# A change to a kernel

A Trainium2 kernel in raw Bass. Each change is traced through the code before it is run; then its result is given, and at the end why.

## The inputs

The reference program's inputs, by name, type and shape:

~~~text
L0_attn_x: float32 [4, 512, 256]
L0_attn_wq: float32 [256, 256]
L0_attn_bq: float32 [256]
L0_attn_wk: float32 [256, 256]
L0_attn_bk: float32 [256]
L0_attn_wv: float32 [256, 256]
L0_attn_bv: float32 [256]
L0_attn_wg: float32 [256, 256]
L0_attn_bg: float32 [256]
L0_attn_wo: float32 [256, 256]
L0_attn_bo: float32 [256]
L0_attn_gn_w: float32 [256]
L0_attn_gn_b: float32 [256]
L0_attn_gamma: float32 [16]
L0_ffn_gate_kernel: float32 [256, 8]
L0_ffn_w0_kernel: float32 [8, 256, 512]
L0_ffn_w1_kernel: float32 [8, 256, 512]
L0_ffn_wo_kernel: float32 [8, 512, 256]
L0_c: float32 [4, 256]
L0_wmod: float32 [256, 1536]
~~~

## The kernel

This version passes the check below. Parts that the changes do not touch are left out, as marked.

~~~python
from contextlib import ExitStack
import concourse.bass as bass
from concourse import mybir
F32 = mybir.dt.float32
F32R = mybir.dt.float32r
I32 = mybir.dt.int32
U32 = mybir.dt.uint32
ALU = mybir.AluOpType
ACT = mybir.ActivationFunctionType
AX = mybir.AxisListType
P = 128
B, S, D = 4, 512, 256
H, DH = 16, 16
FT = D // P
HPT = H // FT
NC = S // P
NTOK = B * S
E, F = 8, 512
KF = F // P
TOPK = 2
# ... lines 21 to 25 left out
N_TILES = (NTOK * TOPK + E * (P - 1)) // P
# ... lines 27 to 57 left out
class Ring:
    def __init__(self, items, banks, full, drained):
        self.place = {(b, n): i for i, (b, n, _) in enumerate(items)}
        self.who = [w for _, _, w in items]
        self.banks, self.full, self.drained = banks, full, drained
    def bank(self, b, name):
        return self.banks[self.place[b, name] % len(self.banks)]
    def filled(self, b, name):
        return self.place[b, name] + 1
    def drain_of(self, i):
        w = self.who[i]
        return self.drained[w], self.who[:i + 1].count(w)
    def drains(self, b, name):
        return self.drain_of(self.place[b, name])
# ... lines 72 to 74 left out
def adaln_block(nc, x, wq, bq, wk, bk, wv, bv, wg, bg, wo, bo, gn_w, gn_b, gamma,
                gate_k, w0, w1, wo_e, c, wmod, out):
    ctx = ExitStack()
    with ctx:
        offset = {}
        def sb(name, shape, dt=F32):
            offset[name] = nc.sbuf_base
            return ctx.enter_context(nc.sbuf_tensor(name, shape, dt))
# ... lines 83 to 88 left out
        xs = sb("xs", [P, B * NC, D])
        wq_s, wk_s, wv_s, wg_s, wo_s = (sb(n, [P, FT, D]) for n in ("wq_s", "wk_s", "wv_s", "wg_s", "wo_s"))
# ... lines 91 to 98 stand in the diff
        hmask = sb("hmask", [P, HPT])
        par, bqp, blk32 = sb("par", [P, 2]), sb("bqp", [P, 2, FT]), sb("blk32", [P, 2 * DH])
# ... lines 101 to 114 left out
        hT = sb("hT", [P, FT, S])
        parts = sb("parts", [P, FT, S])
# ... lines 117 to 119 left out
        kT, qd = sb("kT", [P, FT, S]), sb("qd", [P, FT, S])
        qeo = sb("qeo", [P, FT, NCH, 2, CH])
        vx = sb("vx", [P, NC, 2 * D])
        kd = xn
        z = sb("z", [P, FT, S])
# ... lines 125 to 131 stand in the diff
            sb("gt", [P, FT]), sb("gB", [P, FT]))
        st2, mv2 = sb("st2", [P, NC, 6]), sb("mv2", [P, NC, 2])
# ... lines 134 to 142 left out
        c_s, c_t = kT[0:B, 0, 0:D], kT[0:B, 1, 0:D]
# ... lines 144 to 146 left out
        vd, vt, pk = sb("vd", [P, NC]), sb("vt", [P, NC]), sb("pk", [P, 2, NC])
# ... lines 148 to 153 left out
        ecol_i, ecol, tile_i, tile_f = (sb("ecol_i", [E, 1], I32), sb("ecol", [E, 1]),
                                        sb("tile_i", [E, N_TILES], I32), sb("tile_f", [E, N_TILES]))
        ge, ine, row0 = (tile_i[:, :].bitcast(F32), sb("ine", [E, N_TILES])[:, :], sb("row0", [E, N_TILES])[:, :])
        tab = sb("tab", [E, 2, N_TILES])
        tabi = [sb(f"tabi{u}", [1, 2, N_TILES], I32) for u in range(2)]
# ... lines 159 to 170 left out
        eth, ein = ([smf[:, v, u * F:(u + 1) * F] for u in range(2)] for v in range(2))
# ... lines 172 to 176 left out
        ps = [ctx.enter_context(nc.psum_tensor(f"ps{i}", [P, 512], F32)) for i in range(8)]
        ret = [ps[0], ps[1]]
        up_ps = [[ps[2], ps[3]], [ps[0], ps[1]]]
        down_ps = ps[6][:, 0:D]
        front = Ring(front_items(), ps[2:6], sem("front_full"), {"act": sem("front_act"), "dve": sem("front_dve")})
        tail = Ring(tail_items(), ps[6:8], sem("tail_full"), {"act": sem("tail_act"), "dve": sem("tail_dve")})
        def sems(names):
            return [sem(n) for n in names.split()]
        c_in, wmod_in, bq_in, small_in, w_in, wo_in, we_in, gb_rows = sems(
            "c_in wmod_in bq_in small_in w_in wo_in we_in gb_rows")
        ga_in, sbcb_in = sems("ga_in0 ga_in1"), sem("sbcb_in")
        x_in = sems("x_in0 x_in1 x_in2 x_in3")
# ... lines 189 to 201 stand in the diff
        x2_out, x2_last, shift2, h2n_ready, h2m_ready, h2_ready, row_ready = sems(
            "x2_out x2_last shift2 h2n_ready h2m_ready h2_ready row_ready")
        vd_ready, vt_ready, msk_ready, idx_ready, scattered = sems(
            "vd_ready vt_ready msk_ready idx_ready scattered")
# ... lines 206 to 213 stand in the diff
        SCATTERS = 16 * TOPK * NC
        def row_loads(i, s):
# ... lines 216 to 219 left out
        def run_steps(eng, step, first=0):
            loops = (N_TILES - 1 - EARLY) // 4
# ... lines 222 to 228 left out
            for i in range(EARLY + 4 * loops, N_TILES + 2):
# ... lines 230 to 253 left out
        def wait(eng, pair):
            if pair is not None:
                eng.wait_ge(pair[0], pair[1])
        def settle(eng, pairs, passed):
            for s, v in pairs:
                eng.wait_ge(s, v)
            eng.sem_inc(passed, 1)
# ... lines 261 to 264 left out
        def _(sp):
# ... lines 266 to 271 left out
            sp.dma_start(c_s, c).then_inc(c_in, 16)
# ... lines 273 to 280 left out
            sp.wait_ge(modrow_ready, 1)
# ... lines 282 to 292 left out
            def store_x(b, done_sem):
                wait(sp, tail.drains(b, "wo23"))
# ... lines 295 to 317 left out
            def load_rows(i, s):
                r = sp.value_load(table(i)[0:1, 0, bass.ds(i, 1)], min_val=0, max_val=PAD_ROW)
                sp.wait_ge(row_used, i + 1)
# ... lines 321 to 352 left out
            sp.wait_ge(added, 16 * N_TILES)
        @block.gpsimd
        def _(pool):
# ... lines 356 to 378 left out
            g.iota(tile_i[:, :], [[1, N_TILES]], base=0, channel_multiplier=0).then_inc(const_ready, 1)
# ... lines 380 to 393 left out
            def group_power(b):
                wait(pool, tail.drains(b, "gn"))
                g.tensor_tensor(grs[:, :], gve[:, :], mhalf[:, 0:FT], ALU.pow).then_inc(grstd, 1)
            def decay_q(b, ft):
                if b == 0 and ft == 0:
                    pool.wait_ge(setup_done, 1)
                pool.wait_ge(qt_ready, FT * b + ft + 1)
                g.tensor_tensor(qd[:, ft, :].rearrange("p (c n) -> p c n", c=NCH),
                                qT[:, ft, :].rearrange("p (c n) -> p c n", c=NCH),
                                qdec[:, ft, 0:CH].unsqueeze(1).broadcast_to([P, NCH, CH]),
                                ALU.mult).then_inc(qd_ready, 1)
            def modulate(b):
# ... lines 406 to 411 left out
                g.tensor_tensor(hv, hv, sbcb[:, 0:D].unsqueeze(1).broadcast_to([P, NC, D]),
                                ALU.add).then_inc(h2_ready, 1)
# ... lines 414 to 419 left out
            def add_bias(b):
# ... lines 421 to 424 left out
                pool.wait_ge(xn_ready, NC * b + NC)
                pool.wait_ge(bog_ready, b + 1)
                g.tensor_tensor(xb, xb, bog.broadcast_to([P, NC, D]), ALU.add).then_inc(x1_ready, 1)
# ... lines 428 to 435 left out
            pool.sem_inc(added_ok, 4)
# ... lines 437 to 464 left out
            def add_rows(i, s, first=False):
                if not first:
                    pool.wait_ge(added, 16 * i)
                    pool.sem_inc(added_ok, 1)
                settle(pool, [(y_done, i + 3)], pool_passed)
                g.indirect_dma_start(out, bass.IndirectOffsetOnAxis(
                    ap=meta[s % 4][:, TOK - D:TOK - D + 1].bitcast(I32), axis=0), ey[s % 2], None,
                    compute_op=ALU.add).then_inc(added, 16)
                if not (isinstance(i, int) and not EARLY <= i + 3 < N_TILES):
# ... lines 474 to 488 left out
            loops = (N_TILES - 3 - EARLY) // 4
# ... lines 490 to 492 left out
            for i in range(EARLY + 4 * loops, N_TILES):
                add_rows(i, i)
        @block.scalar
# ... lines 496 to 502 stand in the diff
            act.dma_start(bv_bc[:, :], bv.partition_broadcast(P)).then_inc(small_in, 16)
            act.dma_start(bo_bc[:, :], bo.partition_broadcast(P)).then_inc(small_in, 16)
            act.dma_start(gam_bc[:, :], gamma.partition_broadcast(P)).then_inc(small_in, 16)
            for ft in range(FT):
                act.dma_start(gcol[:, ft:ft + 1], gamma[ft * HPT:(ft + 1) * HPT].unsqueeze(1).unsqueeze(2)
                              .broadcast_to([HPT, DH, 1])).then_inc(small_in, 16)
            def normed(b):
# ... lines 510 to 512 left out
                for t in range(NC):
                    i = NC * b + t
                    a.activation(xn[:, t, :], tile_of_x(i), ACT.Identity, scale=rs1[:, i:i + 1],
                                 bias=nmr1[:, i:i + 1]).then_inc(xn_ready, 1)
            def features(b):
                for ft in range(FT):
                    act.wait_ge(front.full, front.filled(b, f"hT{ft}"))
                    a.activation(hT[:, ft, :], front.bank(b, f"hT{ft}")[:, :], ACT.Identity,
                                 scale=ca1T[:, ft, b:b + 1], bias=saT[:, ft, b:b + 1])\
                        .then_inc(front.drained["act"], 1)
            def queries(b):
                for ft in range(FT):
                    act.wait_ge(front.full, front.filled(b, f"q{ft}"))
                    src = front.bank(b, f"q{ft}")[:, :]
                    a.activation(qT[:, ft, :], src, ACT.Identity, bias=bq_s[:, ft:ft + 1]).then_inc(qt_ready, 1)
                    for q in range(2):
                        last = a.activation(qeo[:, ft, :, q, :], src.rearrange("p (c n) -> p c n", c=NCH),
                                            ACT.Identity, scale=par[:, q:q + 1], bias=bqp[:, q, ft:ft + 1])
                    last.then_inc(front.drained["act"], 1)
            def keys(b, ft):
                act.wait_ge(front.full, front.filled(b, f"k{ft}"))
                a.activation(kT[:, ft, :], front.bank(b, f"k{ft}")[:, :], ACT.Identity,
# ... lines 535 to 546 stand in the diff
                    for r in range(2):
                        a.activation(ro[:, ft, :].rearrange("p (t r n) -> p t r n", r=2, n=CH)[:, :, r, :],
                                     ret_of(r, ft), ACT.Identity, scale=gA[:, ft:ft + 1],
                                     bias=gB[:, ft:ft + 1]).then_inc(ro_ready, 1)
            def h2_features(b, tiles=range(FT)):
                for ft in tiles:
                    act.wait_ge(tail.full, tail.filled(b, f"h2T{ft}"))
                    a.activation(h2T[b][:, ft, :], tail_bank(b, f"h2T{ft}")[:, :], ACT.Identity,
                                 scale=cb1T[:, ft, b:b + 1], bias=sbT[:, ft, b:b + 1]).then_inc(tail.drained["act"], 1)
            def second_normed(b):
# ... lines 557 to 559 left out
                for t in range(NC):
                    a.activation(h2[:, t, 0:D], tile_of_x(NC * b + t), ACT.Identity, scale=rs2[:, t:t + 1],
                                 bias=nmr2[:, t:t + 1]).then_inc(h2n_ready, 1)
            def top_tanh(b):
                act.wait_ge(vd_ready, b + 1)
                a.activation(vt[:, :], vd[:, :], ACT.Tanh, scale=0.5).then_inc(vt_ready, 1)
            normed(0)
            act.wait_ge(modT_ready, 2)
            features(0)
            act.wait_ge(par_ready, 3)
            for b in range(B):
                p, final = b - 1, b == B - 1
# ... lines 572 to 579 stand in the diff
                keys(b, 1)
                if p >= 0:
                    second_normed(p)
# ... lines 583 to 586 left out
                if p >= 0:
                    if p == 0:
                        act.wait_ge(mod2_ready, 2)
# ... lines 590 to 596 left out
            act.sem_inc(it_act, 1)
            def turn_back(i, s):
# ... lines 599 to 608 stand in the diff
                    act.wait_ge(we_in, 16 * 3 * E)
                e = act.value_load(table(i)[0:1, 1, bass.ds(i, 1)], min_val=0, max_val=E - 1)
                if not (isinstance(i, int) and i == EARLY):
                    settle(act, [((up0_full, up1_full)[which], i)], act_passed)
                a.copy(w_hi[which], expert_up(e, which)).then_inc(w_hi_ready[which], 1)
            def act_step(i, s, between=None):
                if not (isinstance(i, int) and not 0 <= i - 1 < N_TILES):
                    turn_back(i - 1, s - 1)
# ... lines 617 to 623 stand in the diff
            act_step(0, 0)
            group_normed(b)
# ... lines 626 to 633 left out
        def _(dve):
            v = nc.vector
            class Chain:
                def __init__(self, s):
                    self.s, self.k = s, 0
                def inc(self, ins):
                    ins.then_inc(self.s, 1)
                    self.k += 1
                def wait(self):
                    dve.wait_ge(self.s, self.k)
                def link(self, ins):
                    self.inc(ins)
                    self.wait()
            setup, ln1, fr, tl, tb = (Chain(s) for s in (setup_chain, ln1_chain, front_chain, tail_chain, table_chain))
            setup.inc(v.memset(ones[:, :], 1.0))
            setup.inc(v.memset(siluT[:, :, :], 0.0))
            setup.inc(v.memset(zeros, 0.0))
# ... lines 651 to 660 stand in the diff
            def norm_moments(chain, st, mv, ve, nm, ready):
                chain.wait()
                for t in range(NC):
                    chain.inc(v.bn_aggr(mv[:, t, :], st[:, t, :]))
                chain.wait()
                v.tensor_scalar(nm, mv[:, :, 0], -1.0, None, ALU.mult).then_inc(ready, 1)
                v.tensor_scalar(ve, mv[:, :, 1], EPS, None, ALU.add).then_inc(ready, 1)
            def first_stats(b):
                dve.wait_ge(x_in[b], 16)
                for t in range(NC):
                    ln1.inc(v.bn_stats(st1[:, t, :], tile_of_x(b * NC + t)))
# ... lines 672 to 674 left out
            dve.wait_ge(setup_pe, 2)
            mod_ps = ps[5][:, 0:4 * FT * B].rearrange("p (u k b) -> p u k b", u=4, b=B)
            v.tensor_copy(saT, mod_ps[:, 0, :, :]).then_inc(modT_ready, 1)
            v.tensor_scalar(ca1T, mod_ps[:, 1, :, :], 1.0, None, ALU.add).then_inc(modT_ready, 1)
            dve.wait_ge(bq_in, 16)
            dve.wait_ge(const_ready, CONSTS)
            v.tensor_reduce(par[:, :], hmask[:, :].rearrange("p (j q) -> p q j", q=2), AX.X, ALU.add)\
                .then_inc(par_ready, 1)
            dve.wait_ge(par_ready, 1)
            for q in range(2):
                v.tensor_scalar(bqp[:, q, :], bq_s[:, :], par[:, q:q + 1], None, ALU.mult).then_inc(par_ready, 1)
            dve.wait_ge(setup_pe, 3)
            v.tensor_copy(sbT, mod_ps[:, 2, :, :]).then_inc(mod2_ready, 1)
            v.tensor_scalar(cb1T, mod_ps[:, 3, :, :], 1.0, None, ALU.add).then_inc(mod2_ready, 1)
# ... lines 689 to 692 left out
            setup.link(v.tensor_scalar(mmag, mmag, 0.25, None, ALU.max))
            setup.inc(v.tensor_scalar(modrow[64:96, :], modrow[64:96, :], 1.0, None, ALU.add))
            for p0 in (0, 96):
                last = v.scalar_tensor_tensor(out=modrow[p0:p0 + 32, :], in0=msgn[p0:p0 + 32, :], scalar=-1.0,
                                              in1=mmag[p0:p0 + 32, :], op0=ALU.add, op1=ALU.mult)
                setup.inc(last)
            setup.wait()
            v.tensor_copy(gve[:, :], ones[:, 0:FT]).then_inc(modrow_ready, 1)
            dve.wait_ge(small_in, SMALL)
            setup.link(v.tensor_tensor(idch, ident[:, 0:CH], ident[:, CH:2 * CH], ALU.add))
            for h in range(H):
                ft, j, q = h // HPT, h % HPT // 2, h % 2
                setup.inc(v.tensor_tensor_scan(dmask[:, j, ft, q, :], gam_bc[:, h:h + 1].to_broadcast([P, CH]),
                                               idch, 0.0, ALU.mult, ALU.add))
            for ft in range(FT):
                setup.inc(v.memset(qdec[:, ft, 0:1], 1.0))
                setup.inc(v.tensor_tensor_scan(qdec[:, ft, 1:CH + 1], gcol[:, ft:ft + 1].to_broadcast([P, CH]),
                                               zeros, 1.0, ALU.mult, ALU.add))
            setup.inc(v.memset(gch[:, :, :, 0:1], 0.0))
            setup.wait()
            for ft in range(FT):
                setup.inc(v.tensor_copy(gch[:, ft, :, 1:NCH - 1],
                                        qdec[:, ft, CH:CH + 1].unsqueeze(2).broadcast_to([P, 2 * DH, NCH - 2])))
                setup.inc(v.tensor_tensor(kdec[:, ft * HPT:(ft + 1) * HPT].rearrange("p (j q) -> p j q", q=2),
                                          dmask[:, :, ft, :, CH - 1],
                                          gam_bc[:, ft * HPT:(ft + 1) * HPT].rearrange("p (j q) -> p j q", q=2),
                                          ALU.mult))
# ... lines 720 to 726 stand in the diff
            setup.inc(v.tensor_copy(tile_f[:, :], tile_i[:, :]))
            setup.wait()
            dve.sem_inc(setup_done, 1)
            def rows_v(b, n, t0):
                dve.wait_ge(front.full, front.filled(b, n))
                for t in range(2):
                    ins = v.tensor_tensor(heads(vx[:, t0 + t, :], H // 2),
                                          front.bank(b, n)[:, t * D:(t + 1) * D]
                                          .rearrange("p (j q d) -> p j q d", q=2, d=DH),
                                          bv_bc[:, :].rearrange("p (j q d) -> p j q d", q=2, d=DH), ALU.add)
                    if t:
                        ins.then_inc(front.drained["dve"], 1)
                    else:
                        fr.inc(ins)
            def rows_k(b):
                for n, c0 in (("kd01", 0), ("kd23", 2)):
                    dve.wait_ge(front.full, front.filled(b, n))
                    v.tensor_tensor(kd[:, c0:c0 + 2, :].rearrange("p c (h d) -> p c h d", d=DH),
                                    front.bank(b, n)[:, :].rearrange("p (c h d) -> p c h d", c=2, d=DH),
                                    kdec[:, :].unsqueeze(1).unsqueeze(3).broadcast_to([P, 2, H, DH]),
                                    ALU.mult).then_inc(front.drained["dve"], 1)
            def states(b):
                dve.wait_ge(qd_ready, FT * b + FT)
                for r, n in enumerate(("stE", "stO")):
                    dve.wait_ge(tail.full, tail.filled(b, n))
                    for ft in range(FT):
                        src = tail.bank(b, n)[:, ft * NC * 2 * DH:(ft + 1) * NC * 2 * DH]\
                            .rearrange("p (t d) -> p t d", t=NC)
                        m = NC - r
                        ins = v.tensor_tensor(stm[:, ft, :, r:NCH - 1:2].rearrange("p d t -> p t d"), src[:, 0:m, :],
                                              blk32[:, :].unsqueeze(1).broadcast_to([P, m, 2 * DH]), ALU.mult)
                        if ft:
                            ins.then_inc(tail.drained["dve"], 1)
                        else:
                            ins.then_inc(st_masked, 1)
                wait(dve, tail.drains(b, "stO"))
# ... lines 763 to 775 stand in the diff
                    v.tensor_tensor(sm[:, u, j, :, :, :, :].rearrange("p t f q n -> p t (f q n)"),
                                    front.bank(b, n)[:, :].rearrange("p (t m) -> p t m", t=2),
                                    dmask[:, j, :, :, :].rearrange("p f q n -> p (f q n)").unsqueeze(1)
                                    .broadcast_to([P, 2, FT * 2 * CH]),
                                    ALU.mult).then_inc(front.drained["dve"], 1)
            def group_stats(b):
                dve.wait_ge(pv_done, SETS * b + SETS)
                for ft in range(FT):
                    for r in range(2):
                        tl.inc(v.bn_stats(gst[:, ft, r, :], ret[r][:, ft * NC * CH:(ft + 1) * NC * CH]))
                tl.wait()
                tl.inc(v.bn_aggr(gmv[:, 0, :], gst[:, 0, :, :]))
                v.bn_aggr(gmv[:, 1, :], gst[:, 1, :, :]).then_inc(gn_stat, 1)
            def group_center(b):
                dve.wait_ge(gn_full, b + 1)
                gb_ = tail.bank(b, "gn")
                tl.link(v.tensor_copy(gav[:, :, :], gb_[:, 0:2 * FT].rearrange("p (k m) -> p k m", k=FT)))
                tl.link(v.tensor_tensor(gd[:, :], gmv[:, :, 0], gav[:, :, 0], ALU.subtract))
                v.tensor_tensor(gd2[:, :], gd[:, :], gd[:, :], ALU.mult).then_inc(gn_dev, 1)
            def group_variance(b):
                dve.wait_ge(tail.full, tail.filled(b, "gn"))
                v.scalar_tensor_tensor(out=gve[:, :], in0=tail.bank(b, "gn")[:, 8:8 + FT], scalar=EPS,
# ... lines 798 to 809 stand in the diff
                                    z[:, ft, :],
                                    ALU.mult).then_inc(prod_ready, 1)
            def attention_out(b):
                dve.wait_ge(x1_ready, b + 1)
                for n, t0 in (("wo01", 0), ("wo23", 2)):
                    dve.wait_ge(tail.full, tail.filled(b, n))
                    att = tail.bank(b, n)[:, :].rearrange("p (t d) -> p t d", t=2)
                    xv = xs[:, NC * b + t0:NC * b + t0 + 2, :]
                    v.tensor_tensor(xv, xv, att, ALU.add).then_inc(tail.drained["dve"], 1)
                    wait(dve, tail.drains(b, n))
                    for t in range(t0, t0 + 2):
                        tl.inc(v.bn_stats(st2[:, t, :], tile_of_x(NC * b + t)))
                norm_moments(tl, st2, mv2, ve2[:, :], nm2[:, :], ve2_ready)
            def take_logits(b):
                dve.wait_ge(tail.full, tail.filled(b, "logits"))
                v.tensor_copy(lg[:, :, :], tail_bank(b, "logits")[:, 0:NC * E].rearrange("p (t e) -> p t e", e=E))\
                    .then_inc(tail.drained["dve"], 1)
            def choose_top(b):
                wait(dve, tail.drains(b, "logits"))
                for t in range(NC):
                    tl.inc(v.max(mx[:, t, :], lg[:, t, :]))
                tl.wait()
                v.tensor_tensor(vd[:, :], mx[:, :, 0], mx[:, :, 1], ALU.subtract).then_inc(vd_ready, 1)
            def choose_places(b):
                for t in range(NC):
                    tl.inc(v.max_index(ix[:, t, :], mx[:, t, :], lg[:, t, :]))
                tl.wait()
                tl.link(v.tensor_copy(ixf[:, :, :], ix[:, :, 0:TOPK]))
                for k in range(TOPK):
                    tl.inc(v.tensor_tensor(oh[:, k, :, :], erow[:, :].unsqueeze(1).broadcast_to([P, NC, E]),
                                           ixf[:, :, k:k + 1].broadcast_to([P, NC, E]), ALU.is_equal))
                tl.wait()
                v.tensor_tensor(msk[:, :, :], oh[:, 0, :, :], oh[:, 1, :, :], ALU.add).then_inc(msk_ready, 1)
            def choose_weights(b):
# ... lines 844 to 851 stand in the diff
                                           pk[:, k, :].unsqueeze(2).broadcast_to([P, NC, E]), ALU.mult))
                tl.wait()
                v.tensor_tensor(h2[:, :, COMB:COMB + E], cmb[:, 0, :, :], cmb[:, 1, :, :],
                                ALU.add).then_inc(row_ready, 1)
            def places(b):
                dve.wait_ge(tail.full, tail.filled(b, "rank"))
                rk = tail_bank(b, "rank")
                for t in range(NC):
                    tl.link(v.tensor_tensor(carry[:, t + 1, :], carry[:, t, :],
                                            rk[:, 64 + E * t:64 + E * t + E], ALU.add))
                v.tensor_tensor(pos[:, :, :], rk[:, 0:NC * E].rearrange("p (t e) -> p t e", e=E),
                                carry[:, 0:NC, :], ALU.add).then_inc(tail.drained["dve"], 1)
            def rows_of_tokens(b):
                wait(dve, tail.drains(b, "rank"))
                dve.wait_ge(row_ready, b + 1)
                tl.link(v.tensor_tensor(pos[:, :, :], pos[:, :, :], ebase[:, :].unsqueeze(1).broadcast_to([P, NC, E]), ALU.add))
                for k in range(TOPK):
                    tl.inc(v.tensor_tensor(posk[:, k, :, :], oh[:, k, :, :], pos[:, :, :], ALU.mult))
                tl.wait()
                tl.link(v.tensor_reduce(posf[:, :, :], posk[:, :, :, :], AX.X, ALU.add))
                v.tensor_copy(idx[:, :, :], posf[:, :, :]).then_inc(idx_ready, 1)
                tl.link(v.tensor_copy(carry[:, 0, :], carry[:, NC, :]))
            def tiles_of_experts(rnd):
                if rnd:
                    tb.link(v.tensor_tensor(padr[:, :], carry[0:1, 0, :], ebase[0:1, :], ALU.add))
# ... lines 877 to 887 left out
            def tiles_before(rnd):
# ... lines 889 to 892 left out
                else:
                    ins.then_inc(tail.drained["dve"], 1)
                    wait(dve, tail.drains(B - 1, "counts"))
# ... lines 896 to 898 left out
            def tile_columns(rnd):
# ... lines 900 to 904 left out
                else:
                    ins.then_inc(tail.drained["dve"], 1)
                    wait(dve, tail.drains(B - 1, "firsts"))
# ... lines 908 to 922 left out
            def table_rows(rnd):
# ... lines 924 to 928 left out
                v.tensor_scalar(tabi[rnd][:, 0, lo:hi], src[0:1, 128 + lo:128 + hi], float(PAD_ROW), None,
                                ALU.add).then_inc(tab_ready, 1)
# ... lines 931 to 933 left out
                else:
                    ins.then_inc(tail.drained["dve"], 1)
                    wait(dve, tail.drains(B - 1, "fold"))
                    dve.sem_inc(tab_ready, 1)
                dve.wait_ge(tab_ready, 2 * rnd + 2)
            for b in range(B):
# ... lines 940 to 962 left out
                states(b)
                if last:
# ... lines 965 to 976 stand in the diff
                if p >= 0:
                    take_logits(p)
# ... lines 979 to 981 left out
            def take_rows(i, s):
                dve.wait_ge(rt_full, i + 1)
                turned = ps[4][:, 0:D].rearrange("p (k n) -> p k n", k=FT)
                if early(i):
                    v.tensor_copy(rT[s % 2], turned).then_inc(rt_dve, 1)
                else:
                    v.tensor_copy(rT_hi[s % 2], turned).then_inc(rt_hi, 1)
                    dve.wait_ge(rt_hi, i + (1 - EARLY))
# ... lines 990 to 1002 stand in the diff
                e = dve.value_load(table(i)[0:1, 1, bass.ds(i, 1)], min_val=0, max_val=E - 1)
                dve.wait_ge(dn_full, i + 3)
                dve.wait_ge(added_ok, i + 3)
                v.scalar_tensor_tensor(out=ey[s % 2], in0=down_ps,
                                       scalar=meta[s % 4][:, bass.ds(e, 1)], in1=meta[s % 4][:, GB - D:META],
                                       op0=ALU.mult, op1=ALU.mult).then_inc(y_done, 1)
# ... lines 1009 to 1013 left out
            def dve_step(i, s, hidden_made=False):
                const = isinstance(i, int)
                if not hidden_made and not (const and not 0 <= i - 1 < N_TILES):
                    hidden(i - 1, s - 1)
                if not (const and not 0 <= i - 2 < N_TILES):
# ... lines 1019 to 1046 stand in the diff
                dve_step(i, i, hidden_made=i == 2)
                if i == 3:
                    take_logits(b)
# ... lines 1050 to 1060 left out
                elif i == 7:
                    table_rows(1)
            run_steps(dve, dve_step, first=8)
# ... lines 1064 to 1075 stand in the diff
                    for k in range(FT):
                        last = mm(ps[5][:, (u * FT + m) * B:(u * FT + m + 1) * B],
                                  wmod_s[:, k, at * D + m * P:at * D + (m + 1) * P], siluT[:, k, 0:B],
# ... lines 1079 to 1081 left out
            mod_columns(1, 1).then_inc(setup_pe, 1)
            pe.wait_ge(modT_ready, 2)
            def turn_x(b):
                for ft in range(FT):
                    n = f"hT{ft}"
                    if ft == 0:
                        pe.wait_ge(xn_ready, NC * b + NC)
                    wait(pe, front.free(b, n))
                    for t in range(NC):
                        last = tr(front.bank(b, n)[:, t * P:(t + 1) * P], xn[:, t, ft * P:(ft + 1) * P], ident[:, :])
                    last.then_inc(front.full, 1)
            def project(b, w, s, ft):
                n = f"{w}{ft}"
                wait(pe, front.free(b, n))
                for k in range(FT):
                    last = mm(front.bank(b, n)[:, :], s[:, k, ft * P:(ft + 1) * P], hT[:, k, :],
                              start=k == 0, stop=k == FT - 1)
                last.then_inc(front.full, 1)
            def rows_k(b):
                wait(pe, front.drains(b, "k1"))
# ... lines 1102 to 1115 left out
            def state_parts(b):
                wait(pe, front.drains(b, "kd23"))
                wait(pe, front.drains(b, "v23"))
# ... lines 1119 to 1146 left out
            def from_states(b):
                pe.wait_ge(qd_ready, FT * b + FT)
# ... lines 1149 to 1158 left out
            def values(b, u):
                wait(pe, front.drains(b, f"s{u}{PAIRS - 1}"))
# ... lines 1161 to 1201 left out
            def router(b):
                wait(pe, tail_free(b, "logits"))
                wait(pe, tail.drains(b, "h2T1"))
# ... lines 1205 to 1242 left out
            def turn_rows(i, s):
                pe.wait_ge(row_in[s % 2], 16 * row_loads(i, s))
                if not (isinstance(i, int) and i < 1):
                    pe.wait_ge(rt_dve, i)
                for k in range(FT):
                    last = tr(ps[4][:, k * P:(k + 1) * P], rows[s % 2][:, k * P:(k + 1) * P], ident[:, :])
                last.then_inc(rt_full, 1)
# ... lines 1250 to 1256 left out
            mod_columns(3, 4).then_inc(setup_pe, 1)
            pe.wait_ge(w_in, 16 * 4)
            for b in range(B):
                p, final = b - 1, b == B - 1
                wait(pe, front.drains(b, "hT1"))
                project(b, "q", wq_s, 0)
                if b == 0:
                    pe.wait_ge(mod2_ready, 2)
# ... lines 1265 to 1281 left out
                if b == 0:
                    pe.wait_ge(setup_done, 1)
# ... lines 1284 to 1302 left out
                else:
                    pe.wait_ge(tab_ready, 2)
                    wait(pe, front.drains(b, f"s1{PAIRS - 1}"))
# ... lines 1306 to 1309 left out
            def up_early(i, s, e, which, done):
                for k in range(FT):
                    last = mm(up_ps[s % 2][which][:, :], rT[s % 2][:, k, :],
                              weights(e, (which * FT + k) * F, F), start=k == 0, stop=k == FT - 1)
                last.then_inc(done, 1)
            def up(i, s, which, done):
                dst = up_ps[s % 2][which][:, :]
# ... lines 1317 to 1321 left out
                for k in range(FT):
                    last = mm(dst, rT_hi[s % 2][:, k, :], w_lo[which][:, k * F:(k + 1) * F],
# ... lines 1324 to 1330 stand in the diff
                last.then_inc(it_full, 1)
            def down(i, s):
                e = pe.value_load(table(i)[0:1, 1, bass.ds(i, 1)], min_val=0, max_val=E - 1)
                pe.wait_ge(it_act, i + 2)
                pe.wait_ge(y_done, i + 2)
# ... lines 1336 to 1338 left out
                last.then_inc(dn_full, 1)
# ... lines 1340 to 1344 left out
            def pe_step(i, s, between=None, before_second=None, before_down=None):
                e = None
                const = isinstance(i, int)
                here = not (const and i >= N_TILES)
                before = not (const and not 0 <= i - 1 < N_TILES)
                if here:
# ... lines 1351 to 1357 stand in the diff
                if before:
                    turn_hidden(i - 1, s - 1)
                if not (const and i + 1 >= N_TILES):
# ... lines 1361 to 1363 left out
                if here:
                    upward(i, s, e, 1, up1_full)
# ... lines 1366 to 1371 left out
            pe.sem_inc(it_full, 2)
            pe.sem_inc(dn_full, 2)
# ... lines 1374 to 1378 left out
            def banks_drained():
                wait(pe, front.drains(b, "g1"))
            pe_step(1, 1, between=banks_drained, before_down=lambda: wait(pe, tail.drains(b, "wo23")))
# ... lines 1382 to 1407 left out
~~~

## The check

Each version is built for the chip and then run in the instruction-level simulator with its race detector on. The run must end, and the outputs must be finite and agree with the reference within bounds. A version can fail by a data race, a semaphore race, a deadlock, NaN or inf, wrong values, a read of memory that it has not written, or a refusal by the build. The simulator fills memory that was never written with NaN and refuses most reads of bytes that still belong to an earlier tile.

## Change 1, to the kernel above

~~~diff
--- before.py
+++ after.py
@@ -91,8 +91,8 @@
         gate_s = sb("gate_s", [P, FT, E])
         we = sb("we", [P, E, WE])
         wmod_s = we[:, E - 1, :].rearrange("p (k n) -> p k n", k=FT)
-        bq_s, bk_s, bg_s, bgh_s, gnw_s, gnb_s, gcol = (
-            sb(n, [P, FT]) for n in ("bq_s", "bk_s", "bg_s", "bgh_s", "gnw_s", "gnb_s", "gcol"))
+        bq_s, bk_s, bg_s, gnw_s, gnb_s, gcol = (
+            sb(n, [P, FT]) for n in ("bq_s", "bk_s", "bg_s", "gnw_s", "gnb_s", "gcol"))
         bv_bc, bo_bc = sb("bv_bc", [P, D]), sb("bo_bc", [P, D])
         gam_bc = sb("gam_bc", [P, H])
         ident, tri, ones, blkavg = (sb(n, [P, P]) for n in ("ident", "tri", "ones", "blkavg"))
@@ -125,7 +125,6 @@
         sm = sb("sm", [P, SETS, PAIRS, 2, FT, 2, CH])
         smf = sm[:, :, :, :, :, :, :].rearrange("p u j t f q n -> p u (j t f q n)")
         ro = smf[:, 0, FT * S:2 * FT * S].rearrange("p (f n) -> p f n", f=FT)
-        th = smf[:, 1, 0:FT * S].rearrange("p (f n) -> p f n", f=FT)
         gst, gmv, gav, gd, gd2, gve, grs, gA, gt, gB = (
             sb("gst", [P, FT, 2, 6]), sb("gmv", [P, FT, 2]), sb("gav", [P, FT, 2]), sb("gd", [P, FT]),
             sb("gd2", [P, FT]), sb("gve", [P, FT]), sb("grs", [P, FT]), sb("gA", [P, FT]),
@@ -189,13 +188,13 @@
         const_zero, const_ready, tmpl_ready, dve_const = sems("const_zero const_ready tmpl_ready dve_const")
         setup_chain, ln1_chain, front_chain, tail_chain, table_chain = sems(
             "setup_chain ln1_chain front_chain tail_chain table_chain")
-        tanh_c, silu_ready, setup_pe, modT_ready, modrow_ready, bgh_ready, setup_done, par_ready, mod2_ready = sems(
-            "tanh_c silu_ready setup_pe modT_ready modrow_ready bgh_ready setup_done par_ready mod2_ready")
+        silu_c, silu_ready, setup_pe, modT_ready, modrow_ready, setup_done, par_ready, mod2_ready = sems(
+            "silu_c silu_ready setup_pe modT_ready modrow_ready setup_done par_ready mod2_ready")
         gb_out, gsc_out, tmpl_out, tmpl_zero = sems("gb_out gsc_out tmpl_out tmpl_zero")
         wob_ready, bog_ready, x1_ready = sems("wob_ready bog_ready x1_ready")
         ve1_ready, rstd1, shift1, ve2_ready, rstd2, grstd = sems("ve1_ready rstd1 shift1 ve2_ready rstd2 grstd")
-        xn_ready, qt_ready, qd_ready, z_ready, z_done = sems(
-            "xn_ready qt_ready qd_ready z_ready z_done")
+        xn_ready, qt_ready, qd_ready = sems(
+            "xn_ready qt_ready qd_ready")
         pv_done, st_masked, state_ready = sems("pv_done st_masked state_ready")
         gn_stat, gn_full, gn_dev, gn_ab, ro_ready, prod_ready = sems(
             "gn_stat gn_full gn_dev gn_ab ro_ready prod_ready")
@@ -206,8 +205,8 @@
         pad_ready, pad_early, pad_out, tls_ready, table_pe, tab_ready = sems(
             "pad_ready pad_early pad_out tls_ready table_pe tab_ready")
         row_in = sems("row_in0 row_in1")
-        rt_full, rt_dve, row_used, up0_full, up1_full, th_done, in_done, it_full, it_act, dn_full, y_done = sems(
-            "rt_full rt_dve row_used up0_full up1_full th_done in_done it_full it_act dn_full y_done")
+        rt_full, rt_dve, row_used, up0_full, up1_full, silu_done, in_done, it_full, it_act, dn_full, y_done = sems(
+            "rt_full rt_dve row_used up0_full up1_full silu_done in_done it_full it_act dn_full y_done")
         added, added_ok, pool_passed, act_passed = sems("added added_ok pool_passed act_passed")
         rt_hi, w_hi_ready, w_lo_ready = sem("rt_hi"), sems("w0_hi_ready w1_hi_ready"), sems("w0_lo_ready w1_lo_ready")
         SMALL, CONSTS = 16 * 9, 12
@@ -496,7 +495,7 @@
         def _(act):
             a = nc.scalar
             act.wait_ge(c_in, 16)
-            a.activation(c_t, c_s, ACT.Tanh, scale=0.5).then_inc(tanh_c, 1)
+            a.activation(c_t, c_s, ACT.Silu).then_inc(silu_c, 1)
             act.dma_start(bq_s[:, :], col(bq)).then_inc(bq_in, 16)
             for s, v in ((bk_s, bk), (bg_s, bg), (gnw_s, gn_w), (gnb_s, gn_b)):
                 act.dma_start(s[:, :], col(v)).then_inc(small_in, 16)
@@ -535,12 +534,8 @@
                              bias=bk_s[:, ft:ft + 1]).then_inc(front.drained["act"], 1)
             def gate(b, ft):
                 act.wait_ge(front.full, front.filled(b, f"g{ft}"))
-                a.activation(z[:, ft, :], front.bank(b, f"g{ft}")[:, :], ACT.Identity,
-                             bias=bg_s[:, ft:ft + 1]).then_inc(z_ready, 1)
-                a.activation(th[:, ft, :], front.bank(b, f"g{ft}")[:, :], ACT.Tanh, scale=0.5,
-                             bias=bgh_s[:, ft:ft + 1]).then_inc(z_ready, 1)
-                act.wait_ge(z_ready, 2 * (FT * b + ft + 1))
-                act.sem_inc(front.drained["act"], 1)
+                a.activation(z[:, ft, :], front.bank(b, f"g{ft}")[:, :], ACT.Silu,
+                             bias=bg_s[:, ft:ft + 1]).then_inc(front.drained["act"], 1)
             def group_normed(b):
                 act.wait_ge(gn_ab, b + 1)
                 for ft in range(FT):
@@ -572,8 +567,6 @@
                 queries(b)
                 if b == 0:
                     act.wait_ge(small_in, SMALL)
-                    a.mul(bgh_s[:, :], bg_s[:, :], 0.5).then_inc(bgh_ready, 1)
-                    act.wait_ge(bgh_ready, 1)
                 keys(b, 0)
                 if p >= 0:
                     group_normed(p)
@@ -599,10 +592,10 @@
                 act.wait_ge(it_full, i + 3)
                 act.wait_ge(dn_full, i + 1)
                 a.copy(eit[s % 2], ps[5][:, :].rearrange("p (k n) -> p k n", k=KF)).then_inc(it_act, 1)
-            def tanh_part(i, s):
+            def silu_part(i, s):
                 act.wait_ge(up0_full, i + 1)
-                act.wait_ge(in_done, 2 * i + 2)
-                a.activation(eth[s % 2], up_ps[s % 2][0][:, :], ACT.Tanh, scale=0.5).then_inc(th_done, 1)
+                act.wait_ge(in_done, i + 1)
+                a.activation(eth[s % 2], up_ps[s % 2][0][:, :], ACT.Silu).then_inc(silu_done, 1)
             def weights_hi(i, s, which):
                 if isinstance(i, int) and i == EARLY:
                     act.wait_ge(tab_ready, 4)
@@ -617,7 +610,7 @@
                 if between is not None:
                     between()
                 if not (isinstance(i, int) and i >= N_TILES):
-                    tanh_part(i, s)
+                    silu_part(i, s)
                 if not (isinstance(i, int) and not EARLY <= i + 1 < N_TILES):
                     for which in range(2):
                         weights_hi(i + 1, s + 1, which)
@@ -651,10 +644,6 @@
             setup.inc(v.memset(vx[:, :, :], 0.0))
             setup.inc(v.memset(carry[:, 0, :], 0.0))
             setup.inc(v.memset(h2[:, :, COMB:GB], 0.0))
-            dve.wait_ge(tanh_c, 1)
-            setup.link(v.scalar_tensor_tensor(out=c_t, in0=c_t, scalar=1.0, in1=c_s,
-                                              op0=ALU.add, op1=ALU.mult))
-            v.tensor_scalar(c_t, c_t, 0.5, None, ALU.mult).then_inc(silu_ready, 1)
             dve.wait_ge(setup_pe, 1)
             v.tensor_copy(siluT[:, :, 0:B], ps[4][:, 0:FT * B].rearrange("p (k b) -> p k b", k=FT))\
                 .then_inc(silu_ready, 1)
@@ -720,7 +709,6 @@
             setup.inc(v.tensor_copy(blk32[:, :].rearrange("p (q d) -> p q d", q=2),
                                     par[:, :].unsqueeze(2).broadcast_to([P, 2, DH])))
             setup.inc(v.tensor_scalar(blkavg[:, :], blkavg[:, :], 1.0 / DH, None, ALU.mult))
-            setup.inc(v.tensor_scalar(gnb_s[:, :], gnb_s[:, :], 0.5, None, ALU.mult))
             setup.inc(v.tensor_copy(erow[:, :], erow_i[:, :]))
             setup.inc(v.tensor_copy(ebase[:, :], ebase_i[:, :]))
             setup.inc(v.tensor_copy(ecol[:, :], ecol_i[:, :]))
@@ -763,13 +751,7 @@
                 dve.wait_ge(st_masked, 2 * b + 2)
                 flat = [t[:, :, :, :].rearrange("p f d c -> p (f d c)") for t in (state, gch, stm)]
                 v.tensor_tensor_scan(flat[0], flat[1], flat[2], 0.0, ALU.mult, ALU.add).then_inc(state_ready, 1)
-            def gates(b, ft):
-                dve.wait_ge(z_ready, 2 * (FT * b + ft + 1))
-                v.scalar_tensor_tensor(out=z[:, ft, :], in0=th[:, ft, :], scalar=1.0, in1=z[:, ft, :],
-                                       op0=ALU.add, op1=ALU.mult).then_inc(z_done, 1)
             def masks(b, u):
-                if u:
-                    dve.wait_ge(z_done, FT * b + (1 if b == B - 1 else FT))
                 for j in range(PAIRS):
                     n = f"s{u}{j}"
                     dve.wait_ge(front.full, front.filled(b, n))
@@ -798,12 +780,11 @@
                                        in1=gav[:, :, 1], op0=ALU.add, op1=ALU.add).then_inc(tail.drained["dve"], 1)
             def group_scale(b):
                 dve.wait_ge(grstd, b + 1)
-                tl.link(v.scalar_tensor_tensor(out=gA[:, :], in0=grs[:, :], scalar=0.5, in1=gnw_s[:, :],
-                                               op0=ALU.mult, op1=ALU.mult))
+                tl.link(v.tensor_tensor(gA[:, :], grs[:, :], gnw_s[:, :], ALU.mult))
                 tl.link(v.tensor_tensor(gt[:, :], gav[:, :, 0], gA[:, :], ALU.mult))
                 v.tensor_tensor(gB[:, :], gnb_s[:, :], gt[:, :], ALU.subtract).then_inc(gn_ab, 1)
             def gated(b):
-                dve.wait_ge(z_done, FT * b + FT)
+                wait(dve, front.drains(b, f"g{FT - 1}"))
                 for ft in range(FT):
                     dve.wait_ge(ro_ready, 2 * FT * b + 2 * ft + 2)
                     v.tensor_tensor(ro[:, ft, :], ro[:, ft, :],
@@ -844,8 +825,8 @@
                 tl.inc(v.tensor_copy(h2[:, :, TOK:TOK + 1].rearrange("p t a -> p (t a)").bitcast(I32),
                                      tokid[:, NC * b:NC * b + NC]))
                 dve.wait_ge(vt_ready, b + 1)
-                for k, sg in ((0, 0.25), (1, -0.25)):
-                    tl.inc(v.tensor_scalar(pk[:, k, :], vt[:, :], sg, 0.25, ALU.mult, ALU.add))
+                for k, sg in ((0, 0.5), (1, -0.5)):
+                    tl.inc(v.tensor_scalar(pk[:, k, :], vt[:, :], sg, 0.5, ALU.mult, ALU.add))
                 tl.wait()
                 for k in range(TOPK):
                     tl.inc(v.tensor_tensor(cmb[:, k, :, :], oh[:, k, :, :],
@@ -965,12 +946,9 @@
                     tile_columns(0)
                 if b == 0:
                     first_stats(2)
-                gates(b, 0)
                 masks(b, 0)
                 if last:
                     table_rows(0)
-                else:
-                    gates(b, 1)
                 if b == 0:
                     first_stats(3)
                 masks(b, 1)
@@ -990,13 +968,9 @@
                     v.tensor_tensor(rT_lo[s % 2], turned, rT_hi[s % 2].bitcast(F32), ALU.subtract).then_inc(rt_dve, 1)
                 dve.wait_ge(added_ok, i + 1)
                 v.tensor_copy(meta[s % 4][:, :].bitcast(I32), rows[s % 2][:, D:ROW].bitcast(I32)).then_inc(row_used, 1)
-            def silu_mul(i, s):
-                dve.wait_ge(th_done, i + 1)
-                v.scalar_tensor_tensor(out=eth[s % 2], in0=eth[s % 2], scalar=1.0, in1=up_ps[s % 2][0][:, :],
-                                       op0=ALU.add, op1=ALU.mult).then_inc(in_done, 1)
             def hidden(i, s):
                 dve.wait_ge(up1_full, i + 1)
-                dve.wait_ge(in_done, 2 * i + 5)
+                dve.wait_ge(silu_done, i + 1)
                 dve.wait_ge(it_full, i + 1)
                 v.tensor_tensor(ein[s % 2], eth[s % 2], up_ps[s % 2][1][:, :], ALU.mult).then_inc(in_done, 1)
             def weighted(i, s):
@@ -1019,28 +993,23 @@
                     weighted(i - 2, s - 2)
                 if not (const and not 0 <= i + 1 < N_TILES):
                     take_rows(i + 1, s + 1)
-                if not (const and not 0 <= i < N_TILES):
-                    silu_mul(i, s)
                 if not (const and not EARLY <= i + 1 < N_TILES):
                     weights_lo(i + 1, s + 1)
             b = B - 1
             dve.sem_inc(row_used, 2)
-            dve.sem_inc(in_done, 4)
+            dve.sem_inc(in_done, 2)
             dve.sem_inc(y_done, 2)
             take_rows(0, 0)
             group_stats(b)
             group_center(b)
             places(b - 1)
-            gates(b, 1)
             group_variance(b)
             rows_of_tokens(b - 1)
             group_scale(b)
             take_rows(1, 1)
-            silu_mul(0, 0)
             gated(b)
             hidden(0, 0)
             attention_out(b)
-            silu_mul(1, 1)
             take_rows(2, 2)
             hidden(1, 1)
             for i in range(2, 8):
@@ -1064,12 +1033,12 @@
         @block.tensor
         def _(pe):
             mm, tr = nc.tensor.matmul, nc.tensor.transpose
-            pe.wait_ge(silu_ready, 1)
+            pe.wait_ge(silu_c, 1)
             pe.wait_ge(const_ready, CONSTS)
             for k in range(FT):
                 last = tr(ps[4][:, k * B:(k + 1) * B], c_t[:, k * P:(k + 1) * P], ident[0:B, 0:B])
             last.then_inc(setup_pe, 1)
-            pe.wait_ge(silu_ready, 2)
+            pe.wait_ge(silu_ready, 1)
             pe.wait_ge(wmod_in, 16)
             def mod_columns(u, at):
                 for m in range(FT):
@@ -1324,7 +1293,7 @@
                               start=False, stop=k == FT - 1)
                 last.then_inc(done, 1)
             def turn_hidden(i, s):
-                pe.wait_ge(in_done, 2 * i + 6)
+                pe.wait_ge(in_done, i + 3)
                 pe.wait_ge(it_act, i + 1)
                 for k in range(KF):
                     last = tr(ps[5][:, k * P:(k + 1) * P], ein[s % 2][:, k * P:(k + 1) * P], ident[:, :])
@@ -1351,7 +1320,7 @@
                     if early(i):
                         e = pe.value_load(table(i)[0:1, 1, bass.ds(i, 1)], min_val=0, max_val=E - 1)
                     pe.wait_ge(rt_dve, i + 1)
-                    pe.wait_ge(in_done, 2 * i + 2)
+                    pe.wait_ge(in_done, i + 1)
                     upward(i, s, e, 0, up0_full)
                 if between is not None:
                     between()
~~~

### Trace

1. The diff, hunk by hunk.
   - Lines 91 and 125: `bgh_s` (8 bytes per partition) and the alias `th` are dropped.
   - Lines 189 and 206: `tanh_c` and `th_done` become `silu_c` and `silu_done`. `bgh_ready`, `z_ready`, `z_done` go.
   - 496: ACT writes `c_t` with Silu.
   - 535: `gate` is one Silu into `z` that increments the act drain.
   - 572: the `bgh_s` multiply goes.
   - 599, 617: `silu_part` writes `eth`, waiting `in_done` at i+1.
   - 651: the DVE work on `c_t` goes, with a `setup.link`.
   - 720, 798: the halves on `gnb_s` and `gA` go. `gated` waits on the drain of g1.
   - 763, 965: `gates` and the `z_done` wait in `masks` go.
   - 844: 0.25 becomes 0.5.
   - 990, 1019: `silu_mul` goes. `hidden` waits `silu_done`. The preset is 2.
   - 1064, 1324, 1351: PE thresholds change.

2. Setup of `c_t`. ACT waits `c_in` 16, then `a.activation(c_t, c_s, ACT.Silu).then_inc(silu_c, 1)`. PE waits `silu_c` 1 before the transposes into ps[4]. The only writer of `c_t` is now that activation, so PE sees the finished value. `silu_ready` has one increment left, the copy into `siluT`, and PE waits 1. The counts agree. The Trainium skill's ScalarE page lists Silu among the functions and says a compiler pass puts a table load before each activation that needs one.

3. Waits that left with the DVE block: `tanh_c` 1 and the wait of `setup.link`, which covered every earlier `setup.inc`, including `memset(siluT)`. Can the copy into `siluT[:, :, 0:B]` now meet that memset? The order on DVE is memset of `ones`, `siluT`, `zeros`, `vx`, `carry`, `h2`, then `dve.wait_ge(setup_pe, 1)`, then the copy. The copy reads ps[4], not `siluT`, so this is write after write on one engine. The Trainium skill's VectorE page says the next op does not start until the pipe empties, and limits its warning to read after write, where an intervening op removes the staleness. Three memsets, `vx` among them, stand between.
   PE reads `siluT` after `silu_ready`; could an unfinished memset be visible to it? The copy is a later DVE instruction, and that queue is strict FIFO. The passing `group_stats` likewise signals the first `bn_aggr` through the second's `gn_stat`. Whether the detector asks for a semaphore on this same-engine write pair is not shown, so a small risk stays. The other memsets are covered by the later `setup.link` on `mmag`, before `setup_done`.

4. `gate`. Formerly two activations then `act.sem_inc(front.drained["act"], 1)`; now one activation carries the increment. It is still one act increment per gate item, so ring counts stay. The bias `bg_s` arrives by `small_in`: four column loads, three broadcasts, two `gcol` loads, 9 × 16 = SMALL, awaited by ACT ahead of `keys(b, 0)`. The bank is read once, and its drain follows that read.

5. Readers of `z`. `gated(b)` waits `front.drains(b, "g1")`. Gate 0 precedes gate 1 on ACT's FIFO, so both halves are written. Can gate of batch b overwrite `z` while `gated(b-1)` reads it? The call site of `gate` is left out, but its place among ACT's calls is unchanged. In the old version ACT wrote `z` at the same place, under the same bank wait, so the dropped DVE work did not hold it back. Nothing in the diff moves that write earlier.

6. `masks`. The old wait for u=1 protected `th` = smf[:, 1, 0:1024], which masks(b, 1) overwrites. With `th` gone there is no such reader. What else did `gates(b, 0)` order? masks(b, 0) overwrites `ro` = smf[:, 0, 1024:2048], read by PE's output projection of the previous batch. `attention_out` waits `tail.full` for wo23 on DVE; its call in the loop is in the left-out lines 940 to 962, or elsewhere unseen. The score wait `front.full` of s0j also sits on PE's later instructions, and MATMULs complete in program order per the TensorE page. Previous reads of sm by `values` are similarly behind `pv_done` in `group_stats`. No printed access loses its order.

7. Arithmetic. Old: (tanh(x/2)+1)·x = 2·silu(x). The gate product therefore had halves in `gA` and `gnb_s`; both are removed, and `gB = gnb - mean*gA` scales with them. In the experts the same factor 2 met 0.25 ± 0.25·vt; now silu meets 0.5 ± 0.5·vt, which is the sigmoid of the logit difference. For c, the 0.5 and the `+1` both went. Every factor is matched.

8. `in_done`, first trips. Preset 2; hidden(i) brings it to i+3.
   - silu_part(0) waits 1 and silu_part(1) waits 2, both met by the preset. silu_part(2) waits 3, which is hidden(0), the last reader of eth[0].
   - PE up(0) waits 1, up(1) waits 2, up(2) waits 3. hidden(0) itself waited `silu_done` 1, so ACT's read of ps[2] is over before up(2) writes it, and DVE's read of ps[3] too.
   - turn_hidden(0) waits 3 = hidden(0); turn_hidden(1) waits 4.

9. A middle and the last trip. At i=10: silu_part waits 11 = hidden(8), with the same parity; up(10) waits 11; turn_hidden(10) waits 13 = hidden(10). N_TILES = (4096 + 1016) // 128 = 39. At the last, i=38: silu_part waits 39 = hidden(36), turn_hidden waits 41 = hidden(38), and `silu_done` reaches 39, which hidden(38) waits for. `it_full` i+1 still protects ein against turn_hidden(i-2).

10. Could the shorter DVE order cycle? hidden(0) needs `up1_full` 1 and `silu_done` 1; ACT's silu_part(0) needs `up0_full` 1 and the preset. PE up(0) needs take_rows(0), which DVE does first. act_step(0, 0) precedes group_normed(b) on ACT, and gated(b) precedes hidden(0) on DVE; silu_part(0) needs neither. hidden(1) needs up(1), which needs take_rows(1), issued before `gated`. In steady trips hidden(i-1) follows the previous step's take_rows(i). No cycle closes.

11. `weights_lo` lost the preceding `silu_mul` wait on `th_done`. Is `w_lo` still safe from PE's previous `up`? Its own waits are left out. The old wait implied `up0_full` i+1 but not `up1_full` i+1, so it cannot have protected w_lo[1]. ACT's `weights_hi` waits `up0_full` or `up1_full` before its copy. Nothing printed makes the lost wait necessary. In PSUM, ACT reads up bank 0 and DVE reads up bank 1 of the pair, separate banks.

12. `gA` is a plain `tensor_tensor` on SBUF operands of shape [P, 2], legal on DVE. The link keeps the following read of `gA` ordered.

13. Weighing. Semaphore counts, scales and reuse of `sm` close on the printed lines. The riskiest access is the `siluT` copy after its memset, now without the setup-chain wait; the VectorE rule on starting after the pipe empties closes it for the chip, with some doubt about the detector. The forecast is that the version passes.

Verdict before the run: it passes the check (chance of passing: 70 in 100).

### Result

The version failed with a data race.

~~~text
RaceCondition: Single-core race (core 0)
WRITE(we) without proper synchronization with prior op WRITE(we) which is DVE instruction #2, but this WRITE is only synchronized with DVE instructions through #0.
Prior Instruction I-1732 : DVE Memset out=[dt.float32@we_set+19200:[[24576, 128], [1, 64]]] mode=Const constant=0  update:S[setup_chain]++1
Current Instruction I-1738 : DVE TensorCopy wait:S[setup_pe]>=1 out=[dt.float32@we_set+19200:[[24576, 128], [32, 2], [1, 4]]] in=[dt.float32@ps4_set:[[512, 128], [1, 8]]]  update:S[silu_ready]++1
~~~

## Trying a fix

Step 3 named this pair but let it pass. I-1732, DVE #2, is `memset(siluT)`; I-1738 is the copy, whose `setup_pe` wait orders DVE only through #0. Removing `setup.link` set it off. `setup.wait()` before the copy restores the order.

~~~diff
--- before.py
+++ after.py
@@ -645,4 +645,5 @@
             setup.inc(v.memset(carry[:, 0, :], 0.0))
             setup.inc(v.memset(h2[:, :, COMB:GB], 0.0))
+            setup.wait()
             dve.wait_ge(setup_pe, 1)
             v.tensor_copy(siluT[:, :, 0:B], ps[4][:, 0:FT * B].rearrange("p (k b) -> p k b", k=FT))\
~~~

The added wait counts every earlier `setup.inc`, the `siluT` memset among them, so the copy and all that follows `silu_ready` come after it. It waits only for earlier DVE memsets, adds no increment and no space, and cannot close a cycle. A second fault may still hide in the reuse of `sm` or in left-out waits around `masks` and `weights_lo`; the printed counts agree, so passing is likely. Chance of passing: 80 in 100.

The patched version passed the check.

The run confirms that a wait on `setup_chain` before the copy is enough for this check. The patch cures the fault and gives up no part of the change. It waits for all six memsets where the copy needs only the first two increments, as the removed `setup.link` already did.

## Why change 1 failed

The rule comes from the message: on DVE an overwrite needs a semaphore path from the earlier write or from a later DVE compute instruction, or an explicit drain between, and queue position does not count. Before the change, `setup.link` on `c_t` made its own increment the seventh and waited for all seven, so the memset was known complete.

A chip would likely not be harmed. The Trainium skill's TensorE page calls VectorE's queue strict FIFO, and its VectorE page measured that one intervening op removed stale reads; here four memsets intervene. That measurement is of a read after a write, not of this overwrite, and no chip run is shown.

The trace in hindsight. Step 3 found the right pair, and step 13 still ranked it the riskiest, but both closed it for the chip by the rule that the next op starts when the pipe empties, and left the detector as a small doubt. That is a statement about the chip's timing, used to answer a check that counts semaphores. The same page adds that an op that is not held starts earlier, which step 3 left out.

Its comparison with `group_stats` served another question, whether PE could see an unfinished memset, and says nothing about the overwrite: there the two `bn_aggr` writes go to `gmv[:, 0, :]` and `gmv[:, 1, :]`, which do not overlap.

The printed code showed most of the answer. Every `setup.inc` memset increments `setup_chain`, and after the removal no printed wait on that semaphore precedes the copy. Tracing `setup_pe` back through `silu_c` reaches ACT and `c_in`, never the memset. Most increments of `const_ready` are left out, so for that path the message decides.

Step 3 also miscounted: four memsets stand between (`zeros`, `vx`, `carry`, `h2`), not three. SMALL, the `in_done` thresholds and the 39 tiles stand when recounted.

To carry over. When a change removes a block containing a chain wait on DVE, list every earlier write that this wait completed, and check that each later overlapping read or write still has a semaphore path from it or from a later DVE compute instruction, or an explicit drain between; queue order did not satisfy this checker.
